# A change to a kernel

A Trainium2 kernel in raw Bass. Each change is traced through the code before it is run; then its result is given, and at the end why.

## The inputs

From the reference program:

~~~python
kernel_name = 'mk_recurrent_d1_jaxref_r2_96d178'
~~~

The reference program's inputs, by name, type and shape:

~~~text
L0_attn_x: float32 [8, 1024, 512]
L0_attn_local_qkv_w: float32 [512, 384]
L0_attn_sparse_qkv_w: float32 [512, 384]
L0_attn_memory_bank: float32 [64, 128]
L0_attn_memory_proj_w: float32 [512, 128]
L0_attn_mem_out_w: float32 [256, 128]
L0_attn_mem_out_b: float32 [128]
L0_attn_pred_in_w: float32 [512, 128]
L0_attn_pred_in_b: float32 [128]
L0_attn_pred1_w: float32 [128, 256]
L0_attn_pred1_b: float32 [256]
L0_attn_pred2_w: float32 [256, 128]
L0_attn_pred2_b: float32 [128]
L0_attn_warboss_w: float32 [512, 512]
L0_attn_warboss_b: float32 [512]
L0_ffn_w1: float32 [512, 2048]
L0_ffn_b1: float32 [2048]
L0_ffn_w2: float32 [2048, 512]
L0_ffn_b2: float32 [512]
~~~

## The kernel

This version passes the check below. Parts that the changes do not touch are left out, as marked.

~~~python
from contextlib import ExitStack
from dataclasses import dataclass
import concourse.bass as bass
from concourse import mybir
F32 = mybir.dt.float32
F32R = mybir.dt.float32r
I32 = mybir.dt.int32
ALU = mybir.AluOpType
ACT = mybir.ActivationFunctionType
AX_X = mybir.AxisListType.X
P = 128
B, S, D = 8, 1024, 512
HD, MEM = 128, 64
WIDTH = 2048
KT = D // P
HALF = 512
TILES = S // P
HTILES = HALF // P
CH = WIDTH // P
TOPK = max(1, int(S * 0.1))
ROUNDS = (TOPK + 7) // 8
ROUNDS_S = (TOPK // 2 + 7) // 8
STEPS = 2 + (2 * ROUNDS - 1) + (2 * ROUNDS_S - 1) + 2
SCALE = HD ** -0.5
EPS = 1e-5
LOWEST, HIGHEST = -3.0e38, 3.0e38
RSQRT_SEED = float(0x5F3759DF)
NEWTON = 3
WARM = 48
MP, PI, QL, QS, KL, KS, VL, VS = range(8)
JOBS = ["mp", "pi", "ql", "ms", "p1a", "p1b", "qs", "kl", "wt", "ks", "p2",
        "tr0", "tr1", "tr2", "tr3", "mo", "v01", "v23"]
FIRST_JOBS = ["mp", "pi", "ql", "ms", "p1a", "p1b", "qs", "kl", "ks", "v01", "wt", "tr0", "p2", "tr1", "mo", "tr2",
              "tr3", "v23"]
BANKS = 6
HALVES = 2 * B
LAST = HALVES - 1
U_KS, U_KL, U_VL, U_VS = 0, 2, 4, 6
T_QL, T_QS, T_MEM, T_PRED = range(4)
def jobs(n):
    return FIRST_JOBS if n == 0 else JOBS
ORDER = [(n, name) for n in range(HALVES) for name in jobs(n) if n < LAST or name[:2] != "tr"]
PLACE = {job: KT + i for i, job in enumerate(ORDER)}
OF_PLACE = {p: job for job, p in PLACE.items()}
def product(nc, out, w_hi, w_lo, x_hi, x_lo, first, last):
    nc.tensor.matmul(out, w_hi, x_hi, start=first, stop=False)
    nc.tensor.matmul(out, w_hi, x_lo, start=False, stop=False)
    return nc.tensor.matmul(out, w_lo, x_hi, start=False, stop=last)
def build(nc, x, w, out):
    xnT_d = nc.dram_tensor("xnT_scratch", [2 * B, P, KT, 2, HALF], F32)
    kv_d = nc.dram_tensor("kv_scratch", [B, P, 8, 2, HALF], F32)
    tile_d = nc.dram_tensor("tile_scratch", [B * TILES, P, 2, 4, P], F32)
    ffn_d = nc.dram_tensor("ffn_scratch", [CH, P, 2, 2, D], F32)
    with ExitStack() as outer:
        def sb(name, shape, dt):
            return outer.enter_context(nc.sbuf_tensor(name, shape, dt))
        def sem(name):
            return outer.enter_context(nc.semaphore(name))
        ident = sb("ident", [P, P], F32)
        ww_hi = sb("ww_hi", [P, KT, D], F32R)
        with nc.sbuf_tensor("ww_raw", [P, KT, D], F32) as ww_raw:
# ... lines 62 to 68 left out
        with nc.sbuf_tensor("ffn", [P, 2, 2, D], F32R) as ffn:
            pass
        shared = Shared(
# ... lines 72 to 74 left out
            scores=outer.enter_context(nc.psum_tensor("scores", [P, S], F32)),
# ... lines 76 to 81 left out
        first = stage1(nc, outer, x, w, xnT_d, kv_d, tile_d, ffn_d, shared)
# ... lines 83 to 85 left out
            def _(sp):
                first.sync(sp)
                second.sync(sp)
            @block.gpsimd
            def _(pool):
                first.gpsimd(pool)
                second.gpsimd(pool)
            @block.scalar
            def _(act):
                first.scalar(act)
                second.scalar(act)
            @block.vector
            def _(dve):
                first.vector(dve)
                second.vector(dve)
            @block.tensor
            def _(pe):
                first.tensor(pe)
                second.tensor(pe)
# ... lines 105 to 112 left out
class Shared:
# ... lines 114 to 134 left out
    kv_st: object
    tiles_st: object
    ks_first: object
    kl_first: object
# ... lines 139 to 156 left out
    def sc(self):
        return self.early[:, 0, :]
    def larger(self):
        return self.early[:, 1, 0:S // 2]
    def smaller(self):
        return self.early[:, 1, S // 2:S]
    def prob(self, i):
        return self.early[:, 2 + i, :]
    def top_l(self):
        return self.ranks[:, 0:8 * ROUNDS]
    def top_s(self):
        return self.ranks[:, 104:105 + 8 * ROUNDS_S]
    def ranked(self):
        return self.ranks[:, 168:169 + 8 * ROUNDS_S]
    def scalars(self):
        kth, nms, mxl, nml = (self.ranks[:, 232:233], self.ranks[:, 234:236], self.ranks[:, 236:237],
                              self.ranks[:, 238:239])
        return kth, nms, mxl, nml, self.ranks[:, 240:242], self.ranks[:, 242:244]
HI, LOW = 0, 1
W1, W2 = 0, 1
def stage1(nc, outer, x, w, xnT_d, kv_d, tile_d, ffn_d, shared):
# ... lines 178 to 180 left out
    scores = shared.scores
    kv_st, tiles_st = shared.kv_st, shared.tiles_st
    XP, PIN, WT = range(3)
    LO = ["xp", "pin", "gelu", "wt"]
    LOW_OF = {"mp": "xp", "pi": "pin", "wt": "wt"}
    KV_SLOT = {"ks": 0, "kl": 1}
    SM_LOADS, BIAS_LOADS = 4, 5
    MIXING_AT, MIXING_BEHIND = (2, 3, 4, 5), "v23"
    FFN_AT = {True: "ks", False: "qs"}
    CONSTS = 3
    LN_VAR = 3
    with ExitStack() as ctx:
        def sb(name, shape, dt):
            return ctx.enter_context(nc.sbuf_tensor(name, shape, dt))
        def sem(name):
            return outer.enter_context(nc.semaphore(name))
        kv_out = sb("kv_out", [P, 4, 2, HALF], F32R)
        tiles_out = sb("tiles_out", [P, HTILES, 2, 4, P], F32R)
        wp_hi = sb("wp_hi", [P, KT, 8 * P], F32R)
        wp_lo = sb("wp_lo", [P, KT, 8 * P], F32R)
# ... lines 201 to 216 left out
        we = sb("we", [P, HTILES, 2, MEM], F32)
        wp = tiles_out[:, :, :, :, :].rearrange("p t i s n -> p t (i s n)").bitcast(F32)
        ffn = shared.ffn
        small = shared.small
# ... lines 221 to 228 left out
        ps = ctx.enter_context(nc.psum_tensor("ps1", [P, BANKS, 512], F32))
        mp_in = sem("mp_in")
        w_in = [sem(f"w_in{k}") for k in range(KT)]
        ww_in = sem("ww_in")
        sm_in = sem("sm_in")
        bias_in = sem("bias_in")
        rows_in = sem("rows_in")
        ffn_in = sem("ffn_in")
        ffn_h = sem("ffn_h")
        ffn_l = sem("ffn_l")
        ffn_st = sem("ffn_st")
        kv_l = sem("kv1_l")
        tiles_l = sem("tiles_l")
        consts = sem("consts")
        w_h = sem("w_h")
        w_split = sem("w_split")
        sm_split = sem("sm_split")
        bkT_ps = sem("bkT_ps")
        bkT_out = sem("bkT_out")
        bkT_split = sem("bkT_split")
        bm_ps = sem("bm_ps")
        bm_out = sem("bm_out")
        bm_split = sem("bm_split")
        x_in = sem("x_in")
        x0_in = [sem(f"x0_in{t}") for t in range(HTILES)]
# ... lines 254 to 270 left out
        def done(n, name):
            return PLACE[n, name] + 1
        def bank(n, name):
            return PLACE[n, name] % BANKS
        def bank_free(n, name):
            p = PLACE[n, name]
            return p - BANKS + 1 if p >= BANKS else None
        def lo(n, name):
            return n * len(LO) + LO.index(name) + 1
        def first(n):
            return n == 0
        def sync(sp):
# ... lines 283 to 293 left out
            def column(name):
                return w[name].rearrange("(p a) -> p a", a=1)
# ... lines 296 to 308 left out
            sp.dma_start(half_bias[:, :], w["warboss_b"].partition_broadcast(P)).then_inc(rows_in, 16)
            sp.dma_start(shared.ww_raw[:, :, :], w["warboss_w"].rearrange("(k p) n -> p k n", p=P)).then_inc(ww_in, 16)
            def load_ffn(chunk):
                raw = ffn[:, :, LOW, :].bitcast(F32)
                sp.dma_start(raw[:, W1, :].rearrange("p (k n) -> p k n", n=P),
                             w["w1"].rearrange("(k p) n -> p k n", p=P)[:, :, bass.ds(chunk * P, P)])\
                    .then_inc(ffn_in, 16)
                sp.dma_start(raw[:, W2, :], w["w2"].rearrange("(c p) n -> p c n", p=P)
                             [:, bass.ds(chunk, 1), :].rearrange("p c n -> p (c n)")).then_inc(ffn_in, 16)
            load_ffn(0)
            def first_tile():
                sp.wait_ge(kv_st, 32 * (LAST - 2))
                sp.wait_ge(tiles_st, 16 * (LAST - 2))
                sp.dma_start(shared.tl0[:, :, :, :].bitcast(F32).rearrange("p i s n -> p (i s n)"),
                             tile_d[0, :, :, :, :].rearrange("p i s n -> p (i s n)")).then_inc(shared.tl0_first, 16)
                sp.dma_start(shared.ks[:, :, :, :].bitcast(F32).rearrange("p u s n -> p (u s n)"),
                             kv_d[0, :, U_KS:U_KS + 2, :, :].rearrange("p u s n -> p (u s n)"))\
                    .then_inc(shared.ks_first, 16)
            def first_local():
                sp.dma_start(shared.kl[:, :, :, :].bitcast(F32).rearrange("p u s n -> p (u s n)"),
                             kv_d[0, :, U_KL:U_KL + 2, :, :].rearrange("p u s n -> p (u s n)"))\
                    .then_inc(shared.kl_first, 16)
            def first_slot():
                sp.wait_ge(job_done, done(LAST - 1, "v23"))
                sp.wait_ge(xnT_st, 16 * LAST)
                sp.dma_start(xnT[:, 0, :, :, :].bitcast(F32).rearrange("p k s n -> p (k s n)"),
                             xnT_d[0, :, :, :, :].rearrange("p k s n -> p (k s n)")).then_inc(shared.xnT_first, 16)
                sp.dma_start(shared.tl1[:, :, :, :].bitcast(F32).rearrange("p i s n -> p (i s n)"),
                             tile_d[1, :, :, :, :].rearrange("p i s n -> p (i s n)")).then_inc(shared.tl1_first, 16)
                sp.dma_start(shared.w10[:, :, :].bitcast(F32).rearrange("p s n -> p (s n)"),
                             ffn_d[0, :, W1, :, :].rearrange("p s n -> p (s n)")).then_inc(shared.w10_first, 16)
                sp.dma_start(shared.w12[:, :, :].bitcast(F32).rearrange("p s n -> p (s n)"),
                             ffn_d[2, :, W1, :, :].rearrange("p s n -> p (s n)")).then_inc(shared.w12_first, 16)
            def first_ffn():
                for to, of, ready in ((shared.w11[:, :, :], ffn_d[1, :, W1, :, :], shared.w11_first),
                                      (shared.w20[:, :, :], ffn_d[0, :, W2, :, :], shared.w20_first)):
                    sp.dma_start(to.bitcast(F32).rearrange("p s n -> p (s n)"),
                                 of.rearrange("p s n -> p (s n)")).then_inc(ready, 16)
            def steps(b):
                for hh in range(2):
                    n = 2 * b + hh
                    def load_half():
                        sp.wait_ge(xn_ready, n + 2)
                        sp.dma_start(xin[:, :, :],
                                     x[bass.ds(b + 1, 1), hh * HALF:(hh + 1) * HALF, :]
                                     .rearrange("a (t p) d -> p (a t) d", p=P)).then_inc(x_in, 16)
                    if n < LAST - 1:
                        load_half()
                    if n == LAST:
                        first_slot()
                    sp.wait_ge(xlo_ready, KT * (n + 1))
                    sp.dma_start(xnT_d[bass.ds(n, 1), :, :, :, :].rearrange("a p k s n -> p (a k s) n"),
                                 xnT[:, hh, :, :, :].bitcast(F32).rearrange("p k s n -> p (k s) n")).then_inc(xnT_st, 16)
                    def store_kv(first_slot):
                        own = slice(first_slot, first_slot + 2)
                        sp.dma_start(kv_d[bass.ds(b, 1), :, :, :, :]
                                     .rearrange("a p (u h) s n -> p (a u) h (s n)", h=2)[:, own, hh, :],
                                     kv_out[:, own, :, :].bitcast(F32).rearrange("p u s n -> p u (s n)")).then_inc(kv_st, 16)
                    if n == LAST - 2:
                        first_tile()
                    if n == LAST - 1:
                        first_local()
                    def store_ffn():
                        sp.wait_ge(ffn_l, n + 1)
                        sp.dma_start(ffn_d[bass.ds(n, 1), :, :, :, :].rearrange("a p i s n -> p (a i s n)"),
                                     ffn[:, :, :, :].bitcast(F32).rearrange("p i s n -> p (i s n)")).then_inc(ffn_st, 16)
                    if not first(n):
                        store_ffn()
                    sp.wait_ge(kv_l, 4 * n + 2)
                    store_kv(0)
                    def store_tiles():
                        sp.wait_ge(tiles_l, 4 * n + 4)
                        sp.dma_start(tile_d[bass.ds(n * HTILES, HTILES), :, :, :, :]
                                     .rearrange("t p i s n -> p t (i s n)"),
                                     tiles_out[:, :, :, :, :].bitcast(F32).rearrange("p t i s n -> p t (i s n)"))\
                            .then_inc(tiles_st, 16)
                    if first(n):
                        store_ffn()
                        store_tiles()
                    sp.wait_ge(ffn_st, 16 * n + 16)
                    if n < LAST:
                        load_ffn(n + 1)
                    else:
                        first_ffn()
                    if not first(n):
                        store_tiles()
                    sp.wait_ge(kv_l, 4 * n + 4)
                    store_kv(2)
            for b in range(B):
                steps(b)
            sp.wait_ge(xnT_st, 16 * 2 * B)
        def gpsimd(pool):
            pool.memset(sm[MEM:P, 6, :], 0.0).then_inc(consts, 1)
            pool.wait_ge(consts, 1)
            pool.memset(ident[:, :], 0.0).then_inc(consts, 1)
            pool.wait_ge(consts, 2)
            pool.affine_select(out=ident[:, :], in_=ident[:, :], compare_op=ALU.not_equal, fill=1.0,
                               base=0, pattern=[[-1, P]], channel_multiplier=1).then_inc(consts, 1)
            def left(value, hi, ready):
                pool.tensor_tensor(value, value.bitcast(F32), hi.bitcast(F32), ALU.subtract).then_inc(ready, 1)
            def steps(b):
                for hh in range(2):
                    n = 2 * b + hh
                    slots = {"ql": T_QL, "qs": T_QS, "kl": "kl", "ks": "ks", "p2": T_PRED, "mo": T_MEM,
                             "v01": 0, "v23": 1}
                    for name in (name for name in jobs(n) if name in slots):
                        slot = slots[name]
                        pool.wait_ge(bank_read, done(n, name))
                        if name in ("kl", "ks"):
                            left(kv_out[:, KV_SLOT[name], LOW, :], kv_out[:, KV_SLOT[name], HI, :], kv_l)
                        elif name in ("v01", "v23"):
                            c = slice(2 * P * slot, 2 * P * (slot + 1))
                            left(kv_out[:, 2:4, LOW, c], kv_out[:, 2:4, HI, c], kv_l)
                        else:
                            left(tiles_out[:, :, LOW, slot, :], tiles_out[:, :, HI, slot, :], tiles_l)
                        if name == FFN_AT[first(n)]:
                            pool.wait_ge(ffn_h, n + 1)
                            left(ffn[:, :, LOW, :], ffn[:, :, HI, :], ffn_l)
            for b in range(B):
                steps(b)
        def scalar(act):
            def weights(k):
                act.wait_ge(w_in[k], 32)
                nc.scalar.activation(wp_hi[:, k, 2 * P:8 * P], wp[:, k, 2 * P:8 * P], ACT.Copy).then_inc(w_h, 1)
            def tokens(k):
                act.wait_ge(job_done, k + 1)
                nc.scalar.activation(xnT[:, 0, k, HI, :], ps[:, k, :], ACT.Copy).then_inc(bank_read, 1)
            for t in (1, 3):
                act.dma_start(xin[:, t, :], x[0, t * P:(t + 1) * P, :]).then_inc(x0_in[t], 16)
# ... lines 438 to 447 left out
            def steps(b):
                for hh in range(2):
                    n = 2 * b + hh
                    for name in jobs(n):
# ... lines 452 to 463 left out
                            for t in range(HTILES):
                                last = nc.scalar.activation(we[:, t, 0, :], mscore[:, t, :], ACT.Exp,
                                                            bias=nmx[:, t:t + 1], accum_out=esum[:, t:t + 1])
                        elif name in ("p1a", "p1b"):
                            c = int(name == "p1b")
                            last = nc.scalar.activation(gelu[:, c, :], src, ACT.Gelu, bias=b_p1[:, c:c + 1])
                        elif name in ("ql", "qs", "p2", "mo"):
                            if name == "ql":
                                if first(n):
                                    act.wait_ge(w_first, 1)
                                    act.wait_ge(w_split, 5)
                                else:
                                    act.wait_ge(tiles_st, 16 * n)
                            slot = {"ql": T_QL, "qs": T_QS, "p2": T_PRED, "mo": T_MEM}[name]
                            value = tiles_out[:, :, LOW, slot, :].bitcast(F32)
                            high = tiles_out[:, :, HI, slot, :]
                            src = src.rearrange("p (t n) -> p t n", n=P)
                            if name in ("p2", "mo"):
                                bias = b_p2 if name == "p2" else b_mo
                                nc.scalar.activation(value, src, ACT.Identity, bias=bias[:, :])
                                last = nc.scalar.activation(high, src, ACT.Identity, bias=bias[:, :])
                            else:
                                nc.scalar.activation(value, src, ACT.Copy)
                                last = nc.scalar.activation(high, src, ACT.Copy)
                        elif name in ("kl", "ks"):
                            if name == "kl":
                                if not first(n):
                                    act.wait_ge(kv_st, 32 * n)
                            nc.scalar.activation(kv_out[:, KV_SLOT[name], LOW, :].bitcast(F32), src, ACT.Copy)
                            last = nc.scalar.activation(kv_out[:, KV_SLOT[name], HI, :], src, ACT.Copy)
                        elif name in ("v01", "v23"):
                            c = slice(2 * P * int(name == "v23"), 2 * P * int(name == "v23") + 2 * P)
                            src = src.rearrange("p (t h n) -> p t h n", t=2, h=2)
                            nc.scalar.activation(kv_out[:, 2:4, LOW, c].bitcast(F32)
                                                 .rearrange("p h (t n) -> p t h n", n=P), src, ACT.Copy)
                            last = nc.scalar.activation(kv_out[:, 2:4, HI, c]
                                                        .rearrange("p h (t n) -> p t h n", n=P), src, ACT.Copy)
                        else:
                            k = int(name[2])
                            if k == 0:
                                act.wait_ge(xlo_ready, KT * (n + 1))
                                if not first(n):
                                    act.wait_ge(xnT_st, 16 * n)
                            last = nc.scalar.activation(xnT[:, 1 - hh, k, HI, :], src, ACT.Copy)
                        last.then_inc(bank_read, 1)
                        if (n, name) == (0, "mp"):
# ... lines 510 to 518 left out
                        if name == MIXING_BEHIND and n in MIXING_AT:
                            k = MIXING_AT.index(n)
                            act.wait_ge(ww_in, 16)
                            nc.scalar.activation(ww_hi[:, k, :], shared.ww_raw[:, k, :], ACT.Copy).then_inc(ww_h, 1)
                        if (n, name) == (LAST - 1, "qs"):
                            act.wait_ge(shared.ss_done, 1)
                            nc.scalar.activation(shared.sc(), scores[:, :], ACT.Copy, scale=SCALE)\
                                .then_inc(shared.sc_ready, 1)
                        if (n, name) == (LAST, "pi"):
                            act.wait_ge(shared.nml_ready, 1)
                            nc.scalar.activation(shared.prob(0), scores[:, :], ACT.Exp, bias=nml[:, :], scale=SCALE,
                                                 accum_out=sums[:, 0:1]).then_inc(shared.el_ready, 1)
                            act.wait_ge(shared.nms_ready, 1)
                            nc.scalar.activation(shared.prob(1), shared.sc(), ACT.Exp, bias=nms[:, 0:1])\
                                .then_inc(shared.es_ready, 1)
                        if (n, name) == (LAST, "mo"):
                            act.wait_ge(shared.invl_ready, 1)
                            nc.scalar.activation(shared.prob(0), shared.prob(0), ACT.Copy, scale=inv[:, 0:1])\
                                .then_inc(shared.pl_ready, 1)
                        if name == FFN_AT[first(n)]:
                            act.wait_ge(ffn_in, 32 * n + 32)
                            nc.scalar.activation(ffn[:, :, HI, :], ffn[:, :, LOW, :].bitcast(F32), ACT.Copy)\
                                .then_inc(ffn_h, 1)
            for b in range(B):
                steps(b)
        def vector(dve):
            def subtract(out, value, hi):
                return nc.vector.tensor_tensor(out, value, hi.bitcast(F32), ALU.subtract)
            def layer_norm_parts(n):
                if not first(n):
                    nc.vector.sem_clear(ln_step)
                if not first(n):
                    dve.wait_ge(x_in, 16 * n)
                step = [0]
                def link(ins):
                    ins.then_inc(ln_step, 1)
                    step[0] = step[0] + 1
                    dve.wait_ge(ln_step, step[0])
# ... lines 557 to 588 left out
            def layer_norm(n):
                for _ in layer_norm_parts(n):
                    pass
# ... lines 592 to 597 left out
            for k in range(KT):
                dve.wait_ge(bank_read, k + 1)
                subtract(xnT[:, 0, k, LOW, :], ps[:, k, :], xnT[:, 0, k, HI, :])\
                    .then_inc(xlo_ready, 1)
            def low_weights(m, size):
                c = slice(m * P, (m + size) * P)
                subtract(wp_lo[:, :, c], wp[:, :, c], wp_hi[:, :, c]).then_inc(w_split, 1)
            dve.wait_ge(w_h, 1 + KT)
            low_weights(QL, 1)
            low_weights(QS, 1)
            def small_weights():
                dve.wait_ge(sm_in, 16 * SM_LOADS)
                dve.wait_ge(consts, CONSTS)
                nc.vector.tensor_copy(sm_hi[:, :, :], sm[:, 0:6, :]).then_inc(sm_split, 1)
                dve.wait_ge(sm_split, 1)
                subtract(sm_lo[:, :, :], sm[:, 0:6, :], sm_hi[:, :, :]).then_inc(sm_split, 1)
            top_l, top_s, ranked = shared.top_l(), shared.top_s(), shared.ranked()
            larger, smaller, step = shared.larger(), shared.smaller(), shared.step
            def first_search():
                done = [1]
                def count(ins):
                    ins.then_inc(step, 1)
                    done[0] += 1
                    return done[0]
# ... lines 622 to 627 left out
                for r in range(ROUNDS):
                    own = slice(8 * r, 8 * r + 8)
                    dve.wait_ge(step, l_step)
                    l_step = count(nc.vector.max(top_l[:, own], larger[:, :]))
                    if r < ROUNDS_S:
                        own_s = slice(1 + 8 * r, 9 + 8 * r)
                        dve.wait_ge(step, s_step)
                        s_step = count(nc.vector.max(top_s[:, own_s], smaller[:, :]))
                    if r < ROUNDS - 1:
                        dve.wait_ge(step, l_step)
                        l_step = count(nc.vector.match_replace(larger[:, :], top_l[:, own], larger[:, :], LOWEST))
                    if r < ROUNDS_S - 1:
                        dve.wait_ge(step, s_step)
# ... lines 641 to 654 left out
            def steps(b):
                for hh in range(2):
# ... lines 657 to 671 left out
                    if n in parts:
                        next(parts[n])
                    if n == LAST:
                        dve.wait_ge(shared.sl_done, 1)
                        nc.vector.tensor_reduce(mxl[:, :], scores[:, :], AX_X, ALU.max).then_inc(shared.nml_step, 1)
# ... lines 677 to 680 left out
                    part = ps[:, bank(n, "ms"), :].rearrange("p (t i m) -> p t i m", i=2, m=MEM)
                    nc.vector.tensor_copy(mscore[:, :, :], part[:, :, 1, :]).then_inc(ms_step, 1)
                    dve.wait_ge(ms_step, 2 * n + 1)
                    nc.vector.tensor_tensor(mscore[:, :, :], mscore[:, :, :], part[:, :, 0, :], ALU.add)\
# ... lines 685 to 723 left out
                    for k in range(KT):
                        dve.wait_ge(bank_read, done(n, f"tr{k}"))
                        subtract(xnT[:, 1 - hh, k, LOW, :], ps[:, bank(n, f"tr{k}"), :],
                                 xnT[:, 1 - hh, k, HI, :]).then_inc(xlo_ready, 1)
                    if first(n):
                        dve.wait_ge(rows_in, 16 * 2)
# ... lines 730 to 741 left out
        def tensor(pe):
            def transposes(k, bk):
                for t in range(HTILES):
                    last = nc.tensor.transpose(ps[:, bk, t * P:(t + 1) * P], xn[:, t, k * P:(k + 1) * P],
                                               ident[:, :])
                return last
# ... lines 748 to 750 left out
            def first_transposes(t, k):
                return nc.tensor.transpose(ps[:, k, t * P:(t + 1) * P], xn[:, t, k * P:(k + 1) * P], ident[:, :])
# ... lines 753 to 783 left out
            def bank_projection():
                pe.wait_ge(bkT_split, 1)
                pe.wait_ge(sm_split, 2)
                product(nc, scores[:, 0:P], bkT_s[:, 0, :, :], bkT_s[:, 1, :, :], sm_hi[:, 1, :],
                        sm_lo[:, 1, :], True, True).then_inc(bm_ps, 1)
            def first_scores(slot, keys, ready):
                tl0 = shared.tl0
                for j in range(2):
                    last = product(nc, scores[:, j * 512:(j + 1) * 512], tl0[:, HI, slot, :], tl0[:, LOW, slot, :],
                                   keys[:, j, HI, :], keys[:, j, LOW, :], True, True)
                last.then_inc(ready, 1)
# ... lines 795 to 885 left out
def stage2(nc, outer, x, xnT_d, kv_d, tile_d, ffn_d, shared, out):
# ... lines 887 to 889 left out
    HC = CH // HTILES
    BC = 2 * CH
    W1_RING, W2_RING, TL_RING = 2, 4, 4
    kv_st, tiles_st = shared.kv_st, shared.tiles_st
    SLOTS = B * TILES
    CHUNKS = HALVES * CH
    with ExitStack() as ctx:
        def sb(name, shape, dt):
            return ctx.enter_context(nc.sbuf_tensor(name, shape, dt))
        def sem(name):
            return outer.enter_context(nc.semaphore(name))
# ... lines 901 to 922 left out
        hid = ctx.enter_context(nc.psum_tensor("hid", [P, HALF], F32))
        o = ctx.enter_context(nc.psum_tensor("o", [P, D], F32))
        acc = ctx.enter_context(nc.psum_tensor("acc", [P, HTILES, D], F32))
# ... lines 926 to 956 left out
        R_SUMS, R_GATE = 1, 4
        R_MAX, R_INVERSE = (5, 2, 5, 3), (6, 3, 6, 4)
        R_MIX_EVEN, R_MIX_ODD = 1, (None, 5, None, 7)
        def known_first(v, least):
            return v < least
        def mixed_of(m):
            return pT[:, 0, :] if m == SLOTS - 1 else mixed[:, m % 3, :]
        def h_of(C, c):
            if C >= CHUNKS - 2:
                return xnT[:, 0, c % 2, HI, :], xnT[:, 0, c % 2, LOW, :]
            return h_hi[:, c % 2, :], h_lo[:, c % 2, :]
        def head_raw():
            return pT[:, 0, :]
        def last_tanh(t):
            return sc[t // 2][:, (t % 2) * D:(t % 2 + 1) * D]
        def residual_of(m):
            return {SLOTS - 2: larger, SLOTS - 1: smaller}[m] if m >= SLOTS - 2 else xin[:, m % 2, :]
        def sync(sp):
            def load_w1(C, c):
                if C >= CHUNKS:
                    return
                sp.wait_ge(f1_done, C - W1_RING + 1)
                sp.dma_start(w1[c % W1_RING].bitcast(F32).rearrange("p s n -> p (s n)"),
                             ffn_d[c % CH, :, W1, :, :].rearrange("p s n -> p (s n)"))\
                    .then_inc(w1_in[c % W1_RING], 16)
            def load_w2(C, c):
                if C >= CHUNKS:
                    return
                if not known_first(C, W2_RING):
                    sp.wait_ge(f2_done, C - W2_RING + 1)
                sp.dma_start(w2[c % W2_RING].bitcast(F32).rearrange("p s n -> p (s n)"),
                             ffn_d[c % CH, :, W2, :, :].rearrange("p s n -> p (s n)"))\
                    .then_inc(w2_in[c % W2_RING], 16)
            def load_kv(unit, src):
                sp.dma_start(units[unit][:, :, :, :].bitcast(F32).rearrange("p u s n -> p (u s n)"),
                             kv_d[bass.ds(src, 1), :, unit:unit + 2, :, :]
                             .rearrange("a p u s n -> p (a u s n)")).then_inc(kv_in[unit], 16)
            def load_xn(h, parity, src):
                if not known_first(h, 2):
                    sp.wait_ge(f1_done, CH * (h - 1))
                for k in range(KT):
                    sp.dma_start(xnT[:, parity, k, :, :].bitcast(F32).rearrange("p s n -> p (s n)"),
                                 xnT_d[bass.ds(src, 1), :, k, :, :].rearrange("a p s n -> p (a s n)"))\
                        .then_inc(xnT_in[parity][k], 16)
            def load_tl(m, T, src):
                if not known_first(m, TL_RING):
                    sp.wait_ge(mix_done, m - TL_RING + 1)
                sp.dma_start(tl[T % TL_RING][:, :, :, :].bitcast(F32).rearrange("p i s n -> p (i s n)"),
                             tile_d[bass.ds(src, 1), :, :, :, :].rearrange("a p i s n -> p (a i s n)"))\
                    .then_inc(tl_in[T % TL_RING], 16)
            def load_x(m):
                b, T = m // TILES, m % TILES
                if m >= SLOTS - 2:
                    sp.wait_ge(masked, SLOTS)
                elif not known_first(m, 2):
                    sp.wait_ge(fin_ready, m - 1)
                ready = xr_last[T % 2] if m >= SLOTS - 2 else xr_in[T % 2]
                sp.dma_start(residual_of(m), x[b, T * P:(T + 1) * P, :]).then_inc(ready, 16)
            def store(m):
                b, T = m // TILES, m % TILES
                if m < SLOTS - HTILES:
                    sp.wait_ge(fin_ready, m + 1)
                else:
                    sp.wait_ge(fin_last, m + 1 + HTILES - SLOTS)
                sp.dma_start(out[b, T * P:(T + 1) * P, :], gate[:, T % HTILES, :]).then_inc(out_st[T % HTILES], 16)
            def slot(m):
                b, T, F = m // TILES, m % TILES, m - 1
                C = c = HC * F
                nb = b + 1
                def finished():
                    if not known_first(m, 5):
                        store(m - 5)
                    if not known_first(m, 3):
                        load_x(m - 3)
                    if m + 2 < SLOTS:
                        load_tl(m + 2, T + 2, m + 2)
# ... lines 1033 to 1035 left out
                if T == 0 and b < B:
                    sp.wait_ge(pv_done, m - 1)
                    load_kv(U_VL, b)
                if m > 1:
                    load_w1(C + 2, c + 2)
                    load_w2(C + 3, c + 3)
                if F % TILES == 1:
                    load_xn(2 * (F // TILES) + 1, 1, 2 * (F // TILES) + 1)
                if F % TILES == HTILES + 1 and F // TILES < B - 1:
                    load_xn(2 * (F // TILES) + 2, 0, 2 * (F // TILES) + 2)
                load_w1(C + 3, c + 3)
                if m == 1:
                    sp.wait_ge(tiles_st, 16 * HALVES)
                    load_w2(1, 1)
                    sp.wait_ge(kv_st, 32 * HALVES)
                    load_kv(U_VL, 0)
                    load_tl(2, 2, 2)
                    load_w2(2, 2)
                    load_w2(3, 3)
                if T == TILES - 1 and nb < B:
                    sp.wait_ge(sl_done, m + 1)
                    load_kv(U_KL, nb)
                load_w2(C + 4, c + 4)
                if T % 2 == 1:
                    finished()
# ... lines 1061 to 1071 left out
            for m in range(1, SLOTS + 1):
                slot(m)
            for m in (SLOTS - 2, SLOTS - 1):
                load_x(m)
# ... lines 1076 to 1079 left out
        def scalar(act):
            def sparse_scores(m, parity):
                act.wait_ge(ss_done, m + 1)
                if not known_first(m, 2):
                    act.wait_ge(masked, m - 1)
                nc.scalar.activation(sc[parity], scores[:, :], ACT.Copy, scale=SCALE).then_inc(sc_ready, 1)
            def chunk(C, c):
                act.wait_ge(f1_done, C + 1)
                if not known_first(C, 2):
                    act.wait_ge(h_l, C - 1)
                    if C < CHUNKS - 2:
                        act.wait_ge(f2_done, C - 1)
                bias = b1[:, c % CH:c % CH + 1]
                src = o if C == 1 else hid
                nc.scalar.activation(h32[:, c % 2, :], src[:, :], ACT.Relu, bias=bias)
                nc.scalar.activation(h_of(C, c)[0], src[:, :], ACT.Relu, bias=bias).then_inc(h_h, 1)
            def transposed(g, t):
# ... lines 1097 to 1100 left out
                for j in range(2):
                    if not known_first(i, 1):
                        act.wait_ge(pT_l, 2 * i - 1 + j)
                    c = slice(j * 512, (j + 1) * 512)
                    nc.scalar.activation(pT[:, j, :], scores[:, c], ACT.Copy)
                    nc.scalar.activation(pT_s[:, j * HTILES:(j + 1) * HTILES, HI, t, :],
                                         scores[:, c].rearrange("p (t n) -> p t n", n=P), ACT.Copy)\
                        .then_inc(pT_h, 1)
            def head_out(g, head):
                act.wait_ge(pv_done, g + 1)
                act.wait_ge(pT_l, 4 * g + 4)
                nc.scalar.activation(head_raw(), o[:, :], ACT.Copy).then_inc(at_h, 1)
            def gates(m, t):
                act.wait_ge(sum_ready, m + 1)
                if not known_first(m, 1):
                    act.wait_ge(gate_ready, m)
                nc.scalar.activation(th[:, :], gate[:, t, :], ACT.Tanh,
                                     scale=0.5).then_inc(tanh_ready, 1)
            def sparse_probabilities(m, own):
                act.wait_ge(invs_ready, m + 1)
                nc.scalar.activation(prob[own], prob[own], ACT.Copy, scale=inv[:, 1:2]).then_inc(ps_ready, 1)
            def sparse_exponents(m, T):
                act.wait_ge(nms_ready, m + 1)
                nc.scalar.activation(prob[1 + T % 2], sc[T % 2], ACT.Exp,
                                     bias=nms[:, T % 2:T % 2 + 1]).then_inc(es_ready, 1)
            def local_exponents(m):
                act.wait_ge(nml_ready, m + 1)
                nc.scalar.activation(prob[0], scores[:, :], ACT.Exp, bias=nml[:, :], scale=SCALE,
                                     accum_out=sums[:, 0:1]).then_inc(el_ready, 1)
            def local_probabilities(m):
                act.wait_ge(invl_ready, m + 1)
                nc.scalar.activation(prob[0], prob[0], ACT.Copy, scale=inv[:, 0:1])\
                    .then_inc(pl_ready, 1)
            def slot(m):
                T, F = m % TILES, m - 1
                C = c = HC * F
# ... lines 1137 to 1164 left out
            for m in range(1, SLOTS):
                slot(m)
            last = SLOTS - 1
            C = c = HC * last
# ... lines 1169 to 1182 left out
        def gpsimd(pool):
            def lo(out_, value, hi_, ready):
                return nc.gpsimd.tensor_tensor(out_, value, hi_.bitcast(F32), ALU.subtract).then_inc(ready, 1)
            def chunk(C, c):
                pool.wait_ge(h_h, C + 1)
                high, low = h_of(C, c)
                lo(low, h32[:, c % 2, :], high, h_l)
            def transposed(g, t):
                i = 2 * g + t
                for j in range(2):
                    pool.wait_ge(pT_h, 2 * i + j + 1)
                    half = slice(j * HTILES, (j + 1) * HTILES)
                    lo(pT_s[:, half, LOW, t, :], pT[:, j, :].rearrange("p (t n) -> p t n", n=P),
                       pT_s[:, half, HI, t, :], pT_l)
            def head_out(g, head):
                pool.wait_ge(at_h, g + 1)
                at, second = head_raw()[:, 0:2 * P], head_raw()[:, 2 * P:4 * P]
                nc.gpsimd.tensor_tensor(at, at, second, ALU.add).then_inc(at_step, 1)
                pool.wait_ge(at_step, 2 * g + 1)
                nc.gpsimd.tensor_copy(at_hi[:, head, :], at).then_inc(at_step, 1)
                pool.wait_ge(at_step, 2 * g + 2)
                lo(at_lo[:, head, :], at, at_hi[:, head, :], at_l)
            def residual(m):
                t = m % HTILES
                pool.wait_ge(gate_ready, m + 1)
                pool.wait_ge(mix_ready, m + 1)
                nc.gpsimd.tensor_tensor(gate[:, t, :], gate[:, t, :], mixed_of(m), ALU.mult)\
                    .then_inc(prod_ready, 1)
                pool.wait_ge(prod_ready, m + 1)
                pool.wait_ge(xr_in[m % 2], 8 * (m - m % 2) + 16)
                nc.gpsimd.tensor_tensor(gate[:, t, :], gate[:, t, :], residual_of(m), ALU.add)\
                    .then_inc(fin_ready, 1)
            def slot(m):
                C = c = HC * (m - 1)
# ... lines 1217 to 1235 left out
        def vector(dve):
            def apply_threshold(m, T):
                dve.wait_ge(step, 1 + STEPS * (T + 1))
                dve.wait_ge(es_ready, m + 1)
                nc.vector.scalar_tensor_tensor(out=prob[1 + T % 2], in0=sc[T % 2], scalar=kth[:, :],
                                               in1=prob[1 + T % 2], op0=ALU.is_ge, op1=ALU.mult,
                                               accum_out=sums[:, 1:2]).then_inc(masked, 1)
                dve.wait_ge(masked, m + 1)
                nc.vector.reciprocal(inv[:, 1:2], sums[:, 1:2]).then_inc(invs_ready, 1)
            def sums_of_half(h, tiles=range(HTILES)):
                for t in tiles:
                    if t < HTILES - 1:
                        dve.wait_ge(ffn_done, (HTILES - 1) * h + t + 1)
                    else:
                        dve.wait_ge(f2_done, CH * (h + 1))
                    if not known_first(h, 1):
                        dve.wait_ge(out_st[t], 16 * h)
                    nc.vector.tensor_tensor(gate[:, t, :], acc[:, t, :], b2[:, :], ALU.add).then_inc(sum_ready, 1)
            def gates(m, t):
                dve.wait_ge(tanh_ready, m + 1)
                nc.vector.scalar_tensor_tensor(out=gate[:, t, :], in0=th[:, :], scalar=1.0, in1=gate[:, t, :],
                                               op0=ALU.add, op1=ALU.mult).then_inc(gate_ready, 1)
            def mix(m):
                dve.wait_ge(mix_done, m + 1)
                if not known_first(m, 3) and m < SLOTS - 1:
                    dve.wait_ge(prod_ready, m - 2)
                nc.vector.scalar_tensor_tensor(out=mixed_of(m), in0=o[:, :], scalar=0.5, in1=half_bias[:, :],
                                               op0=ALU.mult, op1=ALU.add).then_inc(mix_ready, 1)
            def full_max(m):
                dve.wait_ge(sl_done, m + 1)
                nc.vector.tensor_reduce(mxl[:, :], scores[:, :], AX_X, ALU.max).then_inc(nml_step, 1)
                dve.wait_ge(nml_step, m + 1)
                nc.vector.tensor_scalar(nml[:, :], mxl[:, :], -SCALE, None, ALU.mult).then_inc(nml_ready, 1)
            def full_inverse(m):
                dve.wait_ge(el_ready, m + 1)
                nc.vector.reciprocal(inv[:, 0:1], sums[:, 0:1]).then_inc(invl_ready, 1)
# ... lines 1272 to 1274 left out
                def count(ins):
                    ins.then_inc(step, 1)
                    done[0] += 1
                    return done[0]
# ... lines 1279 to 1320 left out
            def slot(m):
                T = m % TILES
                apply_threshold(m - 1, (T - 1) % TILES)
                if T == 0:
                    nc.vector.sem_clear(step)
                    nc.vector.memset(top_s[:, 0:1], HIGHEST).then_inc(step, 1)
                    dve.wait_ge(step, 1)
                search(m, T)
# ... lines 1329 to 1353 left out
        def tensor(pe):
            def f1(C, c, h):
                r, parity = c % W1_RING, (c // CH) % 2
                if C == 0:
                    pe.wait_ge(shared.bank_read, PLACE[LAST, "wt"] + 1)
                    pe.wait_ge(shared.w10_first, 16)
                    pe.wait_ge(shared.xnT_first, 16)
                elif C == 1:
                    pe.wait_ge(shared.bank_read, PLACE[LAST, "ks"] + 1)
                    pe.wait_ge(shared.w11_first, 16)
                elif C == 2:
# ... lines 1365 to 1378 left out
            def f2(C, c, h, tiles=range(HTILES)):
# ... lines 1380 to 1386 left out
                for t in tiles:
# ... lines 1388 to 1394 left out
                    elif c % CH == CH - 1:
                        last.then_inc(ffn_done, 1)
            def head_scores(r, slot, unit, done):
                for j in range(2):
                    last = product(nc, scores[:, j * 512:(j + 1) * 512], tl[r][:, HI, slot, :],
                                   tl[r][:, LOW, slot, :], units[unit][:, j, HI, :], units[unit][:, j, LOW, :],
                                   True, True)
                last.then_inc(done, 1)
            def transposes(own):
                for j in range(TILES):
                    last = nc.tensor.transpose(scores[:, j * P:(j + 1) * P], prob[own][:, j * P:(j + 1) * P],
                                               ident[:, :])
                last.then_inc(tr_done, 1)
# ... lines 1408 to 1421 left out
            def mix(m, r):
                n = slice((r % 2) * P, (r % 2 + 1) * P)
                for j in range(2):
                    product(nc, o[:, :], at_hi[:, j, n], at_lo[:, j, n], ww_hi[:, j, :], ww_lo[:, j, :],
                            j == 0, False)
                for j in (T_MEM, T_PRED):
                    last = product(nc, o[:, :], tl[r][:, HI, j, :], tl[r][:, LOW, j, :], ww_hi[:, j, :],
                                   ww_lo[:, j, :], False, j == T_PRED)
                last.then_inc(mix_done, 1)
            def sparse_scores(m, T, b):
                r = T % TL_RING
                if m == 1:
                    pe.wait_ge(shared.tl1_first, 16)
                else:
                    pe.wait_ge(tl_in[r], 16 * (m // TL_RING) + (16 if r > 1 else 0))
                if T == 0:
                    pe.wait_ge(kv_in[U_KS], 16 * b)
                head_scores(r, T_QS, U_KS, ss_done)
            def slot(m):
                b, T, F = m // TILES, m % TILES, m - 1
                C, c = HC * F, HC * (F % TILES)
# ... lines 1443 to 1528 left out
def program(nc, ins, out):
    names = {n.removeprefix("L0_attn_").removeprefix("L0_ffn_"): a for n, a in ins.items()}
    build(nc, names["x"], names, out)
_OUT = ((B, S, D), "float32")
_ORDER = ["L0_attn_x", "L0_attn_local_qkv_w", "L0_attn_sparse_qkv_w", "L0_attn_memory_bank",
# ... lines 1534 to 1536 left out
def kernel(**inputs):
# ... lines 1538 to 1543 left out
    for name in _ORDER:
        a = _np.ascontiguousarray(inputs[name])
        arrays[f"in_{name}"] = a
        args[name] = nc.dram_tensor(f"in_{name}", a.shape, _mybir.dt.from_np(a.dtype), kind="ExternalInput").ap()
    shape, dtype = _OUT
    out = nc.dram_tensor("out_0", shape, _mybir.dt.from_np(_np.dtype(dtype)), kind="ExternalOutput").ap()
# ... lines 1550 to 1553 left out
~~~

## The check

Each version is built for the chip and then run in the instruction-level simulator with its race detector on. The run must end, and the outputs must be finite and agree with the reference within bounds. A version can fail by a data race, a semaphore race, a deadlock, NaN or inf, wrong values, a read of memory that it has not written, or a refusal by the build. The simulator fills memory that was never written with NaN and refuses most reads of bytes that still belong to an earlier tile. The race detector takes semaphore waits and drains, with what follows from them, as order. Queue order serves between TensorE's matmuls and transposes, except in the row-tile case below; on another engine it does not order a compute instruction's write after an earlier compute instruction's read, whatever the distance. It also counts as data races, when nothing orders them, two engines on one PSUM bank and 32-partition quadrant, reads included; two matmuls from different row tiles of one tiling mode into one bank and quadrant; and two Pool instructions in which different Q7 cores both read or both write the same 16 partitions, the cores being counted from each operand's start partition. A wait on an engine's compute instruction covers its earlier compute instructions. Most reads of SBUF or PSUM bytes last written under another tensor's name are refused, padding included.

## Change 1, to the kernel above

~~~diff
--- before.py
+++ after.py
@@ -238,6 +238,7 @@
         ffn_l = sem("ffn_l")
         ffn_st = sem("ffn_st")
         kv_l = sem("kv1_l")
+        queries_st = sem("queries_st")
         tiles_l = sem("tiles_l")
         consts = sem("consts")
         w_h = sem("w_h")
@@ -318,7 +319,8 @@
             load_ffn(0)
             def first_tile():
                 sp.wait_ge(kv_st, 32 * (LAST - 2))
-                sp.wait_ge(tiles_st, 16 * (LAST - 2))
+                sp.wait_ge(queries_st, 32)
+                sp.wait_ge(tiles_st, 16 * (LAST - 2) + 16)
                 sp.dma_start(shared.tl0[:, :, :, :].bitcast(F32).rearrange("p i s n -> p (i s n)"),
                              tile_d[0, :, :, :, :].rearrange("p i s n -> p (i s n)")).then_inc(shared.tl0_first, 16)
                 sp.dma_start(shared.ks[:, :, :, :].bitcast(F32).rearrange("p u s n -> p (u s n)"),
@@ -372,26 +374,35 @@
                         sp.wait_ge(ffn_l, n + 1)
                         sp.dma_start(ffn_d[bass.ds(n, 1), :, :, :, :].rearrange("a p i s n -> p (a i s n)"),
                                      ffn[:, :, :, :].bitcast(F32).rearrange("p i s n -> p (i s n)")).then_inc(ffn_st, 16)
-                    if not first(n):
+                    def store_first_tiles(slot):
+                        own = slice(slot, slot + 2)
+                        for part in (HI, LOW):
+                            sp.dma_start(tile_d[bass.ds(n * HTILES, HTILES), :, part, own, :]
+                                         .rearrange("t p i n -> p t (i n)"),
+                                         tiles_out[:, :, part, own, :].bitcast(F32).rearrange("p t i n -> p t (i n)"))\
+                                .then_inc(queries_st if slot == 0 else tiles_st, 16)
+                    if first(n):
+                        sp.wait_ge(tiles_l, 2)
+                        store_first_tiles(0)
+                    else:
                         store_ffn()
                     sp.wait_ge(kv_l, 4 * n + 2)
                     store_kv(0)
-                    def store_tiles():
-                        sp.wait_ge(tiles_l, 4 * n + 4)
-                        sp.dma_start(tile_d[bass.ds(n * HTILES, HTILES), :, :, :, :]
-                                     .rearrange("t p i s n -> p t (i s n)"),
-                                     tiles_out[:, :, :, :, :].bitcast(F32).rearrange("p t i s n -> p t (i s n)"))\
-                            .then_inc(tiles_st, 16)
                     if first(n):
                         store_ffn()
-                        store_tiles()
+                        sp.wait_ge(tiles_l, 4)
+                        store_first_tiles(2)
                     sp.wait_ge(ffn_st, 16 * n + 16)
                     if n < LAST:
                         load_ffn(n + 1)
                     else:
                         first_ffn()
                     if not first(n):
-                        store_tiles()
+                        sp.wait_ge(tiles_l, 4 * n + 4)
+                        sp.dma_start(tile_d[bass.ds(n * HTILES, HTILES), :, :, :, :]
+                                     .rearrange("t p i s n -> p t (i s n)"),
+                                     tiles_out[:, :, :, :, :].bitcast(F32).rearrange("p t i s n -> p t (i s n)"))\
+                            .then_inc(tiles_st, 16)
                     sp.wait_ge(kv_l, 4 * n + 4)
                     store_kv(2)
             for b in range(B):
@@ -421,7 +432,7 @@
                             left(kv_out[:, 2:4, LOW, c], kv_out[:, 2:4, HI, c], kv_l)
                         else:
                             left(tiles_out[:, :, LOW, slot, :], tiles_out[:, :, HI, slot, :], tiles_l)
-                        if name == FFN_AT[first(n)]:
+                        if name == FFN_AT[n < 2]:
                             pool.wait_ge(ffn_h, n + 1)
                             left(ffn[:, :, LOW, :], ffn[:, :, HI, :], ffn_l)
             for b in range(B):
@@ -473,8 +484,12 @@
                                     act.wait_ge(w_first, 1)
                                     act.wait_ge(w_split, 5)
                                 else:
-                                    act.wait_ge(tiles_st, 16 * n)
+                                    act.wait_ge(queries_st, 32)
+                                    if n > 1:
+                                        act.wait_ge(tiles_st, 16 * n + 16)
                             slot = {"ql": T_QL, "qs": T_QS, "p2": T_PRED, "mo": T_MEM}[name]
+                            if (n, name) == (1, "p2"):
+                                act.wait_ge(tiles_st, 32)
                             value = tiles_out[:, :, LOW, slot, :].bitcast(F32)
                             high = tiles_out[:, :, HI, slot, :]
                             src = src.rearrange("p (t n) -> p t n", n=P)
@@ -535,7 +550,7 @@
                             act.wait_ge(shared.invl_ready, 1)
                             nc.scalar.activation(shared.prob(0), shared.prob(0), ACT.Copy, scale=inv[:, 0:1])\
                                 .then_inc(shared.pl_ready, 1)
-                        if name == FFN_AT[first(n)]:
+                        if name == FFN_AT[n < 2]:
                             act.wait_ge(ffn_in, 32 * n + 32)
                             nc.scalar.activation(ffn[:, :, HI, :], ffn[:, :, LOW, :].bitcast(F32), ACT.Copy)\
                                 .then_inc(ffn_h, 1)
@@ -1045,7 +1060,7 @@
                     load_xn(2 * (F // TILES) + 2, 0, 2 * (F // TILES) + 2)
                 load_w1(C + 3, c + 3)
                 if m == 1:
-                    sp.wait_ge(tiles_st, 16 * HALVES)
+                    sp.wait_ge(tiles_st, 16 * HALVES + 16)
                     load_w2(1, 1)
                     sp.wait_ge(kv_st, 32 * HALVES)
                     load_kv(U_VL, 0)
~~~

### Trace

1. The hunks, in diff order.
 - A new semaphore `queries_st`, opened in stage 1.
 - `first_tile`: new wait `queries_st` 32, and the `tiles_st` wait rises by 16.
 - SP `steps`: half 0 stores `tiles_out` as four DMAs (slots 0-1 on `queries_st`, slots 2-3 on `tiles_st`). Later halves keep the single whole store, now inline.
 - Pool: `FFN_AT[n < 2]`, so half 1 does the ffn low part behind "ks".
 - ACT: the "ql" wait becomes `queries_st` 32, plus `tiles_st` 16n+16 for n > 1. A wait `tiles_st` 32 is added at (1, "p2").
 - ACT: the same `FFN_AT[n < 2]`.
 - Stage 2, m == 1: `tiles_st` 16*HALVES+16.

2. Shapes of the new DMAs. `tile_d` is [64, P, 2, 4, P]. `tile_d[bass.ds(n * HTILES, HTILES), :, part, own, :]` with n = 0 has dims t=4, p=128, i=2, n=128. The strides of i and n are 128 and 1, so `(i n)` merges into 256 contiguous elements. `tiles_out[:, :, part, own, :]` has dims p=128, t=4, i=2, n=128 and merges the same way. Both sides become [128, 4, 256]. Partitions lie in dim 0 on the SBUF side, as the Trainium skill's DMA page demands, and the last dim is contiguous. There are 512 runs over 16 engines, far below the descriptor limit. F32R to F32 keeps the width. The operands are legal.

3. Coverage of the four stores. Index 2 of both tensors is HI=0/LOW=1, and `for part in (HI, LOW)` visits both. Slots 0 and 1 are T_QL and T_QS; slots 2 and 3 are T_MEM and T_PRED. The union is the whole half, with no element written twice.

4. Is the data complete at each early store? In half 0 Pool handles ql, qs, kl, ks, v01, p2, mo, v23. `tiles_l` is 1 after ql, 2 after qs, 3 after p2 and 4 after mo. Each `left` follows `pool.wait_ge(bank_read, done(n, name))`, so the ACT high part is complete too. `sp.wait_ge(tiles_l, 2)` therefore covers slots 0-1 and `sp.wait_ge(tiles_l, 4)` covers slots 2-3. While the first pair is read, ACT and Pool write only slots 2 and 3, at disjoint bytes. The raw weights `wp` share this storage, but no ql write starts before `w_split` 5, which is unchanged.

5. Counts on `tiles_st`. Half 0 adds 32 and each later half adds 16, so after half n the value is 16n+32.
 - ACT at n=2 waits 48: after half 1 it is 48.
 - ACT at n=8 waits 144: after half 7 it is 112+32=144.
 - ACT at n=15 waits 256: after half 14 it is 224+32=256.
 - `first_tile` at n=13 waits 16*13+16=224: after half 12 it is 192+32=224.
 - Stage 2 waits 272: after half 15 it is 240+32=272.
 All agree. Any `tiles_st` wait in a left-out line cannot be judged.

6. Can another increment meet one of these waits? For (1, "p2") at 32, the next contributor is half 1's store, behind `tiles_l` 8. That needs p2 and mo of half 1, hence this very wait. For ACT at n=2 and 48, half 2's store needs `tiles_l` 12, which needs ACT past ql. For `first_tile` on SP, half 13's store is issued later by the same SP. Each wait demands the full sum of everything in flight, so the warning about two DMAs sharing one semaphore does not bite: no partial count satisfies it. `queries_st` gets exactly two increments of 16 and is waited on only at 32.

7. Overwriting in half 1. ACT ql writes slot 0 after `queries_st` 32, and qs writes slot 1 later on ACT with the same wait behind it. `JOBS` puts p2 (slot 3) before mo (slot 2). The `tiles_st` 32 wait stands before p2's two activations, and so before mo as well. Pool's LOW writes follow ACT's `bank_read`, which follows those waits. No write reaches bytes that half 0's DMAs still read. At n=2 every slot is covered by 48, which includes half 1's whole store.

8. Do the DRAM readers see queries too? `first_tile` reads `tile_d[0]` after `queries_st` 32 and `tiles_st` 224. `first_slot` on `tile_d[1]` and `load_tl(2, 2, 2)` come later on SP, whose own waits already passed. Tile 2 of half 0 is therefore complete in both slot pairs. That is a wait followed by later issue, not queue order alone.

9. Deadlock around the new SP wait. In half 0 SP now waits `tiles_l` 2, stores, then waits `kv_l` 2. Pool makes ql and qs before kl and ks, so reaching `kv_l` 2 already implied `tiles_l` 2. Nothing in ACT's or Pool's printed path to qs waits for an SP action issued after that point. Next come `store_ffn` (`ffn_l` 1, behind ks), `tiles_l` 4, `ffn_st` 16, `load_ffn(1)`, `kv_l` 4 and `store_kv(2)`. Half 0's ACT and Pool need none of these stores to finish.

10. The moved ffn part. In half 1 ACT passes qs without ffn work. It then does kl (`kv_st` 32, both half 0 kv stores), wt, ks, and waits `ffn_in` 64, fed by `load_ffn(1)` from half 0. Pool after ks waits `ffn_h` 2 and raises `ffn_l` to 2. SP in half 1 sits in `store_ffn` at `ffn_l` 2 before `kv_l` 6. Does anything up to ks in half 1 need a later SP instruction? ACT's waits so far are `queries_st` 32, `kv_st` 32 and `ffn_in` 64, all from half 0. Its `tiles_st` 32 at p2 comes from half 0 as well. tr0 needs `xnT_st` 16, also half 0. The cycle does not form.

11. From half 1 to half 2. SP issues `load_ffn(2)` after `ffn_st` 32. ACT at (2, "qs") waits `ffn_in` 96 and Pool waits `ffn_h` 3. ACT and Pool both use `FFN_AT[n < 2]`, so they agree for every n, and each half does the part exactly once. SP then passes `tiles_l` 8 and `kv_l` 8, so ACT's (2, "ql") wait of 48 and (2, "kl") wait of 64 are reachable.

12. Buffer `ffn` in half 1: ACT's HI write follows `ffn_in` 64, which follows `ffn_st` 16, so half 0's store has finished reading. Pool's LOW write follows `ffn_h` 2, after ACT's read of LOW. The load two DMAs at a time still sums to an exact 64.

13. Left-out DVE and PE lines include the layer norm placement. The printed effects on them are only ACT's and Pool's order within half 1, and no printed DVE or PE wait names an ffn semaphore. One added semaphore is small against the 256 on the core, of which some are reserved, though the total cannot be formed.

14. Weighing: no fault was found. The riskiest new access is half 1's writing of slots 2 and 3 while half 0's second pair may still be in flight. It is closed by `act.wait_ge(tiles_st, 32)` at (1, "p2"), and slots 0 and 1 are closed by `act.wait_ge(queries_st, 32)`. The forecast is a pass, with residual risk in unseen uses of `tiles_st`.

Verdict before the run: it passes the check (chance of passing: 90 in 100).

### Result

The version passed the check. It also gave the right result on a Trainium2 chip.

## Why change 1 passed

A near version failed with a semaphore race:

~~~text
SemaphoreRace: Activation (I-4016) waits for semaphore $102 tiles_st >= 32, which can be met by SP (I-85) (incremented it to 16), SP (I-86) (incremented it to 32) and also by SP (I-92) (incremented it to 48), SP (I-93) (incremented it to 64): on hardware the wait may pass after either.
~~~

From that version to this one:

~~~diff
--- before.py
+++ after.py
@@ -239,4 +239,5 @@
         ffn_st = sem("ffn_st")
         kv_l = sem("kv1_l")
+        queries_st = sem("queries_st")
         tiles_l = sem("tiles_l")
         consts = sem("consts")
@@ -319,5 +320,6 @@
             def first_tile():
                 sp.wait_ge(kv_st, 32 * (LAST - 2))
-                sp.wait_ge(tiles_st, 16 * (LAST - 2) + 48)
+                sp.wait_ge(queries_st, 32)
+                sp.wait_ge(tiles_st, 16 * (LAST - 2) + 16)
                 sp.dma_start(shared.tl0[:, :, :, :].bitcast(F32).rearrange("p i s n -> p (i s n)"),
                              tile_d[0, :, :, :, :].rearrange("p i s n -> p (i s n)")).then_inc(shared.tl0_first, 16)
@@ -379,5 +381,5 @@
                                          .rearrange("t p i n -> p t (i n)"),
                                          tiles_out[:, :, part, own, :].bitcast(F32).rearrange("p t i n -> p t (i n)"))\
-                                .then_inc(tiles_st, 16)
+                                .then_inc(queries_st if slot == 0 else tiles_st, 16)
                     if first(n):
                         sp.wait_ge(tiles_l, 2)
@@ -483,8 +485,10 @@
                                     act.wait_ge(w_split, 5)
                                 else:
-                                    act.wait_ge(tiles_st, 16 * n + (48 if n > 1 else 16))
+                                    act.wait_ge(queries_st, 32)
+                                    if n > 1:
+                                        act.wait_ge(tiles_st, 16 * n + 16)
                             slot = {"ql": T_QL, "qs": T_QS, "p2": T_PRED, "mo": T_MEM}[name]
                             if (n, name) == (1, "p2"):
-                                act.wait_ge(tiles_st, 64)
+                                act.wait_ge(tiles_st, 32)
                             value = tiles_out[:, :, LOW, slot, :].bitcast(F32)
                             high = tiles_out[:, :, HI, slot, :]
@@ -1057,5 +1061,5 @@
                 load_w1(C + 3, c + 3)
                 if m == 1:
-                    sp.wait_ge(tiles_st, 16 * HALVES + 48)
+                    sp.wait_ge(tiles_st, 16 * HALVES + 16)
                     load_w2(1, 1)
                     sp.wait_ge(kv_st, 32 * HALVES)
~~~

The easiest break is half 1's "ql" on Activation, which rewrites slot 0 of `tiles_out` while half 0's stores may still read it. Only the two stores of slots 0-1 have to be finished there; the two of slots 2-3 may be in flight.

The near version counted all four on `tiles_st` and waited 16 * 1 + 16 = 32 at that place. The message names exactly this. SP (I-85) and (I-86) bring the count to 32, but (I-92) and (I-93) also feed it, up to 64, with nothing holding them back until the wait has passed or the first two increments have landed. The matching threshold identifies the wait as the "ql" one, since that version's "p2" waited for 64. The rule comes from the message, and the Trainium skill's DMA page agrees: engines finish independently, so DMAs in flight on one semaphore can fill each other's count.

Here `.then_inc(queries_st if slot == 0 else tiles_st, 16)` gives the query pair its own semaphore, and `act.wait_ge(queries_st, 32)` needs both its increments in full. For `tiles_st`, `act.wait_ge(tiles_st, 32)` at (1, "p2") can be met only by the slots 2-3 pair. Half 1's store waits for `tiles_l` 8, which needs that half's "p2" and "mo".

The trace in hindsight. The forecast was right. Step 6 decided it: each `tiles_st` wait takes the full sum in flight, and `queries_st` gets two increments and is awaited only at 32; step 7 placed the waits before the overwrites. The sums of step 5 recount correctly: 48, 144, 256, 224 and 272.

Step 13 is false where it says "no printed DVE or PE wait names an ffn semaphore": stage 2's vector code prints `dve.wait_ge(ffn_done, ...)`. The true statement is that no printed DVE or PE wait names `ffn_in`, `ffn_h`, `ffn_l` or `ffn_st`.

The result settles the doubts about unseen `tiles_st` waits, unseen vector and tensor lines, and the semaphore total.

To carry over. When one store is split so that a consumer may go on after the first part, check that its wait cannot be met by increments of the later parts still in flight; a part awaited on its own needs its own semaphore, unless the later parts' increments are ordered after that wait or after the increments it counts.
